# A change to a kernel

A Trainium2 kernel in raw Bass. Each change is traced through the code before it is run; then its result is given, and at the end why.

## The inputs

From the reference program:

~~~python
kernel_name = 'mk_flamingo_gated_d1_seqx_r2_9e9e82'
~~~

The reference program's inputs, by name, type and shape:

~~~text
x: float32 [32, 256, 512]
ctx_1024: float32 [32, 256, 512]
g_xattn: float32 [1]
g_ffn: float32 [1]
L0_xattn_w_q: float32 [512, 512]
L0_xattn_b_q: float32 [512]
L0_xattn_w_k: float32 [512, 512]
L0_xattn_b_k: float32 [512]
L0_xattn_w_v: float32 [512, 512]
L0_xattn_b_v: float32 [512]
L0_xattn_w_o: float32 [512, 512]
L0_xattn_b_o: float32 [512]
L0_ffn_weight: float32 [512, 512]
L0_ffn_bias: float32 [512]
~~~

## The kernel

This version passes the check below. Parts that the changes do not touch are left out, as marked.

~~~python
from contextlib import ExitStack
import concourse.bass as bass
from concourse import mybir
F32 = mybir.dt.float32
F32R = mybir.dt.float32r
BF16 = mybir.dt.bfloat16
F8 = mybir.dt.float8e4
ALU = mybir.AluOpType
ACT = mybir.ActivationFunctionType
AX = mybir.AxisListType
P = 128
HEADS = 16
LN_EPS = 1e-5
FP6_MAX = 7.5
SCALE_MIN = 1e-30
FP6_BLOCK = 32
MASKED = 1e37
GRID = 2.0 ** -6
TIE = 2.0 ** -20
SLOTS = HEADS
GROUP = 4
PT_LAG = 3
AV_HEADS = 2 * GROUP
AV_SLOTS = (11, 3)
AV_STEPS = (2, 3)
LAGS = {("q", 0): 1, ("q", 1): 2, ("k", 0): 1, ("k", 1): 1, ("v", 0): 1, ("v", 1): 2, ("o", 0): 3, ("o", 1): 3,
        ("f", 0): 4, ("f", 1): 4, ("dT", 0): 4, ("dT", 1): 4, ("xT", 0): 1, ("xT", 1): 1}
SLOT_WORK = ("q1 q1 q1", "dT0 q1 v1", "v1 v1 v1", "dT1", "f0 f0 f0", "f0 f1 f1", "f1 f1", "xT0 xT1 o0 o0", "o0 o0 o1",
             "o1 o1 o1", "k0 k0 k0", "k0", "q0 q0 q0 q0", "v0 v0 v0", "v0 k1 k1", "k1 k1")
SLOT_WORK_1 = ("", "k0 k0 k0", "k0", "", "", "xT0", "xT1", "", "", "q0", "q0 q0 q0", "v0", "v0 v0 v0", "k1 k1 k1", "k1", "")
LAST_O = ((1, ("dT", 0)), (4, ("dT", 1)), (4, ("o", 0)), (5, ("o", 1)), (9, ("f", 0)), (10, ("f", 1)))
BANKS = 4
WAKING = (12, 16)
PARTS = {"cT": 1, "xT": 1, "dT": 1, "q": 4, "k": 4, "v": 4, "o": 4, "f": 4}
WEIGHT_SLOTS = {"k": (1, (0, 0, 0, 0)), "q": (1, (4, 4, 4, 4)), "v": (1, (6, 9, 9, 9)), "o": (1, (10, 12, 12, 13)),
                "f": (1, (13, 14, 14, 14))}
BIAS_SLOT = 1
ADD_SLOT = 14
WSCALE_SLOT = 8
ROUND_SLOT = 11
STAGES = 5
XB_SLOTS = (5, 6)
LN1_SLOT = SLOTS - 2
XN_SLOT = 1
QUAD = 32
TURN_SLOTS = (3, 5)
TURN_SLOTS_1 = (12, 13)
X_RING = 5
P_RING = 4
def fused_kernel(nc, x, ctx_in, g_xattn, g_ffn, w_q, b_q, w_k, b_k, w_v, b_v, w_o, b_o, w_f, b_f, out):
    B, S, D = x.shape
    T = S // P
    KC = D // P
    DK = D // HEADS
    NB = D // FP6_BLOCK
    NQ = P // QUAD
    SCALE = -float(DK) ** -0.5
    STEPS = B + STAGES - 1
    WEIGHTS = "kqvof"
    w_dram = dict(zip(WEIGHTS, (w_k, w_q, w_v, w_o, w_f)))
    STACK_DMAS = 3 * GROUP // 2
    assert T == 2 and GROUP * DK == P and KC * GROUP == HEADS
    def live(b):
        return not isinstance(b, int) or 0 <= b < B
    def units_of(slot_work):
        return [(s, (name[:-1], int(name[-1]))) for s, names in enumerate(slot_work) for name in names.split()]
# ... lines 67 to 87 left out
    def at(i, n):
        return isinstance(i, int) and i == n
    def some(n):
        return not isinstance(n, int) or n > 0
    with ExitStack() as es:
        def sb(name, shape, dt=F32):
            return es.enter_context(nc.sbuf_tensor(name, shape, dt))
        def pb(name):
            return es.enter_context(nc.psum_tensor(name, [P, 512], F32))
        def sem(name):
            return es.enter_context(nc.semaphore(name))
# ... lines 99 to 109 left out
        add_f = sb("add_f", [P, D])
        xs_yz = sb("xs_yz", [P, X_RING + 1, T, D])
        xs, yz = xs_yz[:, :X_RING], xs_yz[:, X_RING]
        c_quads = sb("c_quads", [P, T * NQ, P])
        c_rows = c_quads[:, :, :].rearrange("p (t n) d -> p t (n d)", t=T)
        cols = sb("cols", [P, T, KC, P])
        xn = sb("xn", [P, T, D])
        aT_hi = sb("aT_hi", [P, KC, S], F32R)
        aT_lo = sb("aT_lo", [P, KC, S], F32R)
        cT_hi = sb("cT_hi", [P, 2, KC, S], F32R)
        cT_lo = sb("cT_lo", [P, 2, KC, S], F32R)
        q_hi = sb("q_hi", [P, 2, S], F32R)
        q_lo = sb("q_lo", [P, 2, S], F32R)
        k_hi = sb("k_hi", [P, 2, S], F32R)
        k_lo = sb("k_lo", [P, 2, S], F32R)
        q_stack = sb("q_stack", [3 * DK, HEADS, S], F32R)
        k_stack = sb("k_stack", [3 * DK, HEADS, S], F32R)
        vs = sb("vs", [P, 2, T, D])
        all_probs = sb("all_probs", [P, P_RING + AV_HEADS, 3 * P])
        probs = all_probs[:, :P_RING, :]
        probsT = all_probs[:, P_RING:, :]
        neg_max = sb("neg_max", [P, 2, T, HEADS])
        den = sb("den", [P, 2, T, HEADS])
        rden = sb("rden", [P, 2, T, HEADS])
        oT_hi = sb("oT_hi", [P, KC, S], F32R)
        oT_lo = sb("oT_lo", [P, KC, S], F32R)
        y8 = sb("y8", [P, T, D], F8)
        stats1 = sb("stats1", [P, T, 6])
# ... lines 138 to 178 left out
        x_in = sem("x_in")
        c_in = sem("c_in")
        out_moved = sem("out_moved")
        stacked = {k: [[sem(f"{k}_stacked{n}_{e}") for e in range(2)] for n in range(2)] for k in "qk"}
# ... lines 183 to 189 left out
        turned = sem("turned")
        done = {k: sem(f"{k}_done") for k in ("xT", "cT", "dT", "q", "k", "v", "o", "f")}
        hi_ok = {k: sem(f"{k}_hi_ok") for k in ("xT", "cT", "dT", "q", "k", "oT")}
        left = {k: sem(f"{k}_left") for k in ("xT", "cT", "dT", "q", "k", "v", "o", "f")}
# ... lines 194 to 211 left out
        def batch_of(t, b):
            return t[bass.ds(b, 1), :, :].rearrange("o (t p) d -> p (o t) d", p=P)
        def wide(a, n):
            return a.unsqueeze(2).to_broadcast([P, a.shape[1], n])
        def blocks(a):
            return a.rearrange("p (n w) -> p n w", w=FP6_BLOCK)
        def column(b):
            return b.rearrange("(c p) -> p c", p=P)
        def across(b):
            return b.partition_broadcast(P)
        def for_steps(step):
            for i in range(STEPS):
                step(i, i)
        def weight_chunks(i, slot):
            for n, w in enumerate(WEIGHTS):
                for c, its_slot in enumerate(WEIGHT_SLOTS[w][1]):
                    if at(i, WEIGHT_SLOTS[w][0]) and slot == its_slot:
                        yield KC * n + c, w, c
        def place(ph, lag):
            return (ph - lag) % X_RING
        def side(ph, lag):
            return (ph - lag) % 2
        def transposed_head(i, s):
            lag = 2 if s >= PT_LAG else 3
            return lag, i - lag, (s - PT_LAG) % SLOTS
        def turn_slots(b):
            return TURN_SLOTS_1 if b == 1 else TURN_SLOTS if b > 1 else ()
        def finished(i, s, ago=1):
            n = SLOTS * i + s - ago
            for kind, half, b, part in work.get((n // SLOTS, n % SLOTS), ()):
                if part == PARTS[kind] - 1:
                    yield kind, half, b
        def bank_of(kind, half, b):
            return proj[place_of[kind, half, b] % BANKS]
        def bank_before(kind, half, b):
            n = place_of[kind, half, b] - BANKS
            return taken[n] if n >= 0 else None
        block = es.enter_context(nc.Block())
        @block.sync
        def _(sp):
            def load_weight(w):
                for n, arrived in enumerate(raw_in[w]):
                    cols = slice(n * D // 2, (n + 1) * D // 2)
                    sp.dma_start(raw[w][:, :, cols],
                                 w_dram[w][:, cols].rearrange("(c p) d -> p c d", p=P)).then_inc(arrived, 16)
            def load_first():
                sp.dma_start(c_rows, batch_of(ctx_in, 0)).then_inc(c_in, 16)
                load_weight("k")
                sp.dma_start(xs[:, 0, :, :], batch_of(x, 0)).then_inc(x_in, 16)
                load_weight("q")
                for t, src in ((gates[:, 0:1], g_xattn), (gates[:, 1:2], g_ffn)):
                    sp.dma_start(t, across(src)).then_inc(small_in, 16)
                for t, src in ((bias_q, b_q), (bias_k, b_k), (bias_v, b_v)):
                    sp.dma_start(t[:, :], column(src), allow_slow_non_contiguous=True).then_inc(small_in, 16)
                load_weight("v")
                for n, arrived in enumerate(raw_in["f"]):
                    sp.dma_start(raw["f"][:, 2 * n:2 * n + 2, :],
                                 w_f[n * S:(n + 1) * S, :].rearrange("(c p) d -> p c d", p=P)).then_inc(arrived, 16)
                for t, src in ((add_o, b_o), (add_f, b_f)):
                    sp.dma_start(t[:, :], across(src)).then_inc(added_in, 16)
                sp.wait_ge(wT_done, KC * (WEIGHTS.index("q") + 1))
                load_weight("o")
            def context(b):
                for g in range(NQ):
                    sp.dma_start(c_quads[g * QUAD:(g + 1) * QUAD, :, :],
                                 ctx_in[b, :, g * P:(g + 1) * P].rearrange("(n l) d -> l n d", l=QUAD)).then_inc(
                                     c_in, 16)
            def stack(kind, b, pair):
                dst, sources = (q_stack, (q_hi, q_lo, q_hi)) if kind == "q" else (k_stack, (k_hi, k_hi, k_lo))
                for j in range(GROUP):
                    for r, src in enumerate(sources):
                        h = 2 * GROUP * pair + j
                        sp.dma_start(dst[r * DK:(r + 1) * DK, h:h + GROUP + 1:GROUP, :].bitcast(F32),
                                     src[j * DK:(j + 1) * DK, :, :].bitcast(F32)).then_inc(
                                         stacked[kind][pair][j // 2], 16)
            def step(i, ph):
                if at(i, 0):
                    load_first()
                elif live(i):
                    if i == 1:
                        sp.wait_ge(done["cT"], 2)
                    else:
                        sp.wait_ge(turned, 2 * (i - 1))
                    context(i)
                    if i == 1:
                        sp.wait_ge(xn_ok, 2)
                    elif 1 < i < X_RING:
                        sp.wait_ge(wT_done, KC * len(WEIGHTS))
                    elif i >= X_RING:
                        sp.wait_ge(out_moved, 16 * T * (i - X_RING + 1))
                    sp.dma_start(xs[:, place(ph, 0), :, :], batch_of(x, i)).then_inc(x_in, 16)
                if live(i - 2):
                    if some(n := HEADS * (i - 2)):
                        sp.wait_ge(max_ok, n)
                    sp.wait_ge(left["k"], 2 * (i - 2) + 2)
                    stack("k", i - 2, 1)
                if live(i - 2):
                    sp.wait_ge(left["q"], 2 * (i - 2) + 2)
                    stack("q", i - 2, 1)
                if live(i - 4):
                    for half in range(T):
                        sp.wait_ge(left["f"], 2 * (i - 4) + half + 1)
                        sp.dma_start(out[i - 4, half * P:(half + 1) * P, :], xs[:, place(ph, 4), half, :]).then_inc(
                            out_moved, 16)
                b = i - 1
                if live(b):
                    if some(b):
                        sp.wait_ge(max_ok, HEADS * (b - 1) + HEADS // 2)
                    sp.wait_ge(left["k"], 2 * b + 1)
                    stack("k", b, 0)
                    sp.wait_ge(left["q"], 2 * b + 1)
                    stack("q", b, 0)
            for_steps(step)
            sp.wait_ge(out_moved, 16 * T * B)
        @block.gpsimd
        def _(pool):
            nc.gpsimd.memset(ident[:, :], 0.0).then_inc(consts, 1)
            nc.gpsimd.memset(causal[:, :], 0.0).then_inc(consts, 1)
            nc.gpsimd.memset(minus_half[:, :], -0.5).then_inc(consts, 1)
            pool.wait_ge(consts, 3)
            nc.gpsimd.affine_select(out=ident[:, :], in_=ident[:, :], compare_op=ALU.not_equal, fill=1.0, base=0,
# ... lines 333 to 335 left out
            def divide(b, h, sd):
                pool.wait_ge(rden_ok, HEADS * b + h + 1)
                for t, cols in enumerate((slice(0, P), slice(P, 3 * P))):
                    p = probs[:, h % P_RING, cols]
                    last = nc.gpsimd.tensor_tensor(p, p, rden[:, sd, t, h:h + 1].to_broadcast([P, (1 + t) * P]),
                                                   ALU.mult)
                last.then_inc(div_ok, 1)
            def deviation(b, t):
                pool.wait_ge(va2, 2 * b + t + 1)
                nc.gpsimd.tensor_tensor(rstd2[:, t:t + 1], var2[:, t:t + 1], minus_half[:, t:t + 1],
                                        ALU.pow).then_inc(rs2, 1)
            def deviation_in(b):
                pool.wait_ge(va1, b + 1)
                nc.gpsimd.tensor_tensor(rstd1[:, :], var1[:, :], minus_half[:, :], ALU.pow).then_inc(rs1, 1)
            def scaled(b, t):
                pool.wait_ge(inv_ok, 2 * b + t + 1)
                nc.gpsimd.tensor_tensor(blocks(yz[:, t, :]), blocks(yz[:, t, :]),
                                        wide(blk_inv[:, t * NB:(t + 1) * NB], FP6_BLOCK),
                                        ALU.mult).then_inc(z_ok[t], 1)
            def dequantised(b, t):
                pool.wait_ge(ident_ok, 2)
                pool.wait_ge(y8_ok[t], b + 1)
                nc.gpsimd.tensor_tensor(blocks(yz[:, t, :]), blocks(y8[:, t, :]),
                                        wide(blk_up[:, t * NB:(t + 1) * NB], FP6_BLOCK),
                                        ALU.mult).then_inc(xd_ok, 1)
            def with_bias(b, t):
                pool.wait_ge(y_ok, 2 * b + t + 1)
                x1 = xs[:, b % X_RING, t, :]
                nc.gpsimd.tensor_tensor(x1, x1, add_f[:, :], ALU.add).then_inc(xf_ok, 1)
            def context_lo(b, t):
                pool.wait_ge(hi_ok["cT"], 2 * b + t + 1)
                tok = slice(t * P, (t + 1) * P)
                nc.gpsimd.tensor_tensor(cT_lo[:, b % 2, :, tok], cols[:, t, :, :], cT_hi[:, b % 2, :, tok].bitcast(F32),
                                        ALU.subtract).then_inc(left["cT"], 1)
            def step(i, ph):
                if at(i, 1):
                    pool.wait_ge(wscale_ok, 4)
                    nc.gpsimd.tensor_tensor(blocks(wf_rows), blocks(wf_rows), wide(wblk_inv, FP6_BLOCK),
                                            ALU.mult).then_inc(wz_ok, 1)
                    pool.wait_ge(w8_ok, 1)
                    nc.gpsimd.tensor_tensor(blocks(wf_rows), blocks(w8_rows), wide(wblk_up, FP6_BLOCK),
                                            ALU.mult).then_inc(wd_ok, 1)
                for s in range(SLOTS):
                    for t, turn_slot in enumerate(turn_slots(i)):
                        if s == turn_slot + 2 and live(i):
                            context_lo(i, t)
                    lag, h = (2, s - 1) if s else (3, SLOTS - 1)
                    if live(i - lag):
                        divide(i - lag, h, side(ph, lag))
                    if at(i, 2) and s == XB_SLOTS[0]:
                        pool.wait_ge(add_ok, 2)
                    if s in XB_SLOTS and live(i - 2):
                        pool.wait_ge(xn_ok, 2 * (i - 2) + 2)
                        xb = xs[:, place(ph, 2), XB_SLOTS.index(s), :]
                        nc.gpsimd.tensor_tensor(xb, xb, add_o[:, :], ALU.add).then_inc(xb_ok, 1)
                    if s == LN1_SLOT + 1 and i != 1 and live(i):
                        deviation_in(i)
                    if i == 2 and s == 0:
                        deviation_in(1)
                    for ago, stage in ((1, deviation), (4, scaled), (7, dequantised), (8, with_bias)):
                        for kind, half, of in finished(i, s, ago):
                            if kind == "o":
                                stage(of, half)
            for_steps(step)
        @block.tensor
        def _(pe):
# ... lines 402 to 404 left out
            def three(out, a_hi, a_lo, b_hi, b_lo, chunks=range(KC)):
                for c in chunks:
                    nc.tensor.matmul(out, a_hi(c), b_hi(c), start=c == 0, stop=False)
                    nc.tensor.matmul(out, a_hi(c), b_lo(c), start=False, stop=False)
                    last = nc.tensor.matmul(out, a_lo(c), b_hi(c), start=False, stop=c == KC - 1)
                return last
            def free_bank(kind, half, b):
                before = bank_before(kind, half, b)
                if before and before[0] == "av":
                    pe.wait_ge(olo_ok, 2 * before[2] + before[1] + 1)
                elif before and before[0] == "bias":
                    pe.wait_ge(add_ok, 1)
                elif before:
                    pe.wait_ge(left[before[0]], 2 * before[2] + before[1] + 1)
            def transpose_weight(u, w, c):
# ... lines 420 to 432 left out
                for m in range(KC):
                    last = nc.tensor.transpose(weight_ps[u % len(weight_ps)][:, m * P:(m + 1) * P],
                                               raw[w][:, m, cols], ident[:, :])
                last.then_inc(wT_done, 1)
            def bias_through_o():
                pe.wait_ge(bv_lo_ok, 1)
                pe.wait_ge(wlo_ok, KC * (WEIGHTS.index("o") + 1))
                free_bank("bias", 0, 0)
                three(bank_of("bias", 0, 0)[:, :], lambda c: oT_hi[:, c, 0:P], lambda c: oT_lo[:, c, 0:P],
                      lambda c: w_hi["o"][:, c, :], lambda c: w_lo["o"][:, c, :]).then_inc(addo_done, 1)
            def scores(b, h):
                n = HEADS * b + h
                bank = s_ps[h % 2]
                if h % 8 in (0, 2):
                    pe.wait_ge(stacked["q"][h // 8][h % 8 // 2], STACK_DMAS * 16 * (b + 1))
                    pe.wait_ge(stacked["k"][h // 8][h % 8 // 2], STACK_DMAS * 16 * (b + 1))
                if some(n - 1):
                    pe.wait_ge(max_ok, n - 1)
                nc.tensor.matmul(bank[:, P:3 * P], q_stack[:, h, P:S], k_stack[:, h, :], start=True, stop=True)
                nc.tensor.matmul(bank[:, 0:P], q_stack[:, h, 0:P], k_stack[:, h, 0:P], start=True,
                                 stop=True).then_inc(s_done, 1)
            def transpose_probs(b, h):
                pe.wait_ge(div_ok, HEADS * b + h + 1)
                if some(n := 8 * b + h // 2):
                    pe.wait_ge(pT_odd if h % 2 else pT_even, n)
                for m in range(3):
                    last = nc.tensor.transpose(pT_ps[h % 2][:, m * P:(m + 1) * P],
                                               probs[:, h % P_RING, m * P:(m + 1) * P], ident[:, :])
                last.then_inc(pT_done, 1)
            def weigh_values(b, r, sd):
                pe.wait_ge(pT_even, 8 * b + 4 * r + 4)
# ... lines 464 to 467 left out
                for half in range(2):
                    for kt in range(T):
                        for j in range(GROUP):
                            d = (AV_HEADS * r + GROUP * half + j) * DK
                            last = nc.tensor.matmul(
# ... lines 473 to 475 left out
                                stop=kt == T - 1, tile_position=(0, j * DK))
                last.then_inc(av_done, 1)
            def unit(kind, half, b, part):
                bank = bank_of(kind, half, b)
                if part == 0:
                    free_bank(kind, half, b)
                if part == 0 and at(b, 0) and kind in WEIGHTS:
                    pe.wait_ge(wlo_ok, KC * (WEIGHTS.index(kind) + 1))
                tok = slice(half * P, (half + 1) * P)
                if kind in ("xT", "cT", "dT"):
                    src = {"xT": xn, "cT": c_rows, "dT": yz}[kind]
                    if kind == "xT":
                        pe.wait_ge(xn_ok, 2 * b + half + 1)
                    elif kind == "cT":
                        pe.wait_ge(c_in, 16)
                    else:
                        pe.wait_ge(xd_ok, 2 * b + half + 1)
                    for c in range(KC):
                        cols = slice(c, D, KC) if kind == "cT" else slice(c * P, (c + 1) * P)
                        last = nc.tensor.transpose(bank[:, c * P:(c + 1) * P], src[:, half, cols], ident[:, :])
                elif kind in ("q", "k"):
                    m = part // 2
                    hi, lo, src = (aT_hi, aT_lo, "xT") if kind == "q" else (cT_hi[:, b % 2], cT_lo[:, b % 2], "cT")
                    if part == 0:
                        pe.wait_ge(left[src], 2 * b + 2)
                    cols = slice((2 * half + m) * P, (2 * half + m + 1) * P)
                    last = three(bank[:, m * S:(m + 1) * S],
                                 lambda c: w_hi[kind][:, c, cols], lambda c: w_lo[kind][:, c, cols],
                                 lambda c: hi[:, c, :], lambda c: lo[:, c, :],
                                 range(part % 2 * KC // 2, (part % 2 + 1) * KC // 2))
                else:
                    hi, lo, src = {"v": (cT_hi[:, b % 2], cT_lo[:, b % 2], "cT"), "o": (oT_hi, oT_lo, None),
                                   "f": (aT_hi, aT_lo, "dT")}[kind]
                    if part == 0 and kind == "o":
                        pe.wait_ge(olo_ok, 2 * b + 2)
                    elif part == 0:
                        pe.wait_ge(left[src], 2 * b + half + 1)
                    last = three(bank[:, :], lambda c: hi[:, c, tok], lambda c: lo[:, c, tok],
                                 lambda c: w_hi[kind][:, c, :], lambda c: w_lo[kind][:, c, :], (part,))
                if part == PARTS[kind] - 1:
                    last.then_inc(done[kind], 1)
            def step(i, ph):
                if at(i, 2):
                    pe.wait_ge(wlo_ok, len(WEIGHTS) * KC)
                    pe.wait_ge(add_ok, 1)
                for s in range(SLOTS):
                    if live(i - 2):
                        scores(i - 2, s)
                    for r in range(2):
                        if s == AV_SLOTS[r] and live(i - AV_STEPS[r]):
                            weigh_values(i - AV_STEPS[r], r, side(ph, AV_STEPS[r]))
                    lag, b, h = transposed_head(i, s)
                    if live(b):
                        transpose_probs(b, h)
                    for kind, half, of, part in work.get((i, s), ()):
                        unit(kind, half, of, part)
                    for chunk in weight_chunks(i, s):
                        transpose_weight(*chunk)
                    if at(i, 1) and s == ADD_SLOT:
                        bias_through_o()
            for_steps(step)
        @block.scalar
        def _(act):
            def weight_hi(u, w, c):
                act.wait_ge(wT_done, u + 1)
                nc.scalar.activation(w_hi[w][:, c, :], weight_ps[u % len(weight_ps)][:, :], ACT.Copy,
                                     scale=weight_scale[w]).then_inc(whi_ok, 1)
            def gates_and_biases():
                act.wait_ge(small_in, 16 * 5)
                nc.scalar.activation(gate[:, :], gates[:, :], ACT.Tanh).then_inc(gate_ok, 1)
                nc.scalar.activation(bias_q[:, :], bias_q[:, :], ACT.Copy, scale=SCALE).then_inc(gate_ok, 1)
                nc.scalar.activation(oT_hi[:, :, 0:P], wide(bias_v[:, :], P), ACT.Copy).then_inc(bv_hi_ok, 1)
                act.wait_ge(gate_ok, 2)
            def exponentials(b, h, sd):
                n = HEADS * b + h
                act.wait_ge(max_ok, n + 1)
                for t, cols in enumerate((slice(0, P), slice(P, 3 * P))):
                    last = nc.scalar.activation(probs[:, h % P_RING, cols], probs[:, h % P_RING, cols], ACT.Exp,
                                                scale=-1.0, bias=neg_max[:, sd, t, h:h + 1],
                                                accum_out=den[:, sd, t, h:h + 1])
                last.then_inc(p_ok, 1)
            def unit(kind, half, b):
                bank = bank_of(kind, half, b)
                if kind in ("o", "f"):
                    return
                act.wait_ge(done[kind], 2 * b + half + 1)
                if kind == "v":
                    if some(n := 2 * (b - 1)):
                        act.wait_ge(av_done, n)
                    nc.scalar.activation(vs[:, side(b, 0), half, :], bank[:, :], ACT.Copy).then_inc(left["v"], 1)
                elif kind in ("q", "k"):
                    if some(n := b + half):
                        for e in range(2):
                            act.wait_ge(stacked[kind][1 - half][e], STACK_DMAS * 16 * n)
                    dst, bias = (q_hi, bias_q) if kind == "q" else (k_hi, bias_k)
                    for m in range(2):
                        last = nc.scalar.activation(dst[:, m, :], bank[:, m * S:(m + 1) * S], ACT.Identity,
                                                    bias=bias[:, 2 * half + m:2 * half + m + 1])
                    last.then_inc(hi_ok[kind], 1)
                else:
                    dst = cT_hi[:, 0] if kind == "cT" else aT_hi
                    if kind == "cT":
                        pass
                    elif kind == "xT":
                        if some(n := 2 * (b - 3) + half + 1):
                            act.wait_ge(done["f"], n)
                    else:
                        act.wait_ge(done["q"], 2 * (min(b + 2, B - 1) if isinstance(b, int) else b + 2) + 2)
                    nc.scalar.activation(dst[:, :, half * P:(half + 1) * P],
                                         bank[:, :].rearrange("p (c k) -> p c k", c=KC),
                                         ACT.Copy).then_inc(hi_ok[kind], 1)
            def context_hi(b, t):
                act.wait_ge(turned, 2 * (b - 1) + t + 1)
                if some(n := 2 * (b - 1)):
                    act.wait_ge(done["k"], n)
                    act.wait_ge(done["v"], n)
                nc.scalar.activation(cT_hi[:, b % 2, :, t * P:(t + 1) * P], cols[:, t, :, :],
                                     ACT.Copy).then_inc(hi_ok["cT"], 1)
            def to_grid(b, t):
                act.wait_ge(gate_ok, 2)
                act.wait_ge(z_ok[t], b + 1)
                nc.scalar.activation(y8[:, t, :], yz[:, t, :], ACT.Copy, scale=GRID, bias=-TIE * GRID,
                                     saturate=False).then_inc(y8_ok[t], 1)
            def output_hi(b, r):
                act.wait_ge(av_done, 2 * b + r + 1)
                if some(n := 2 * b):
                    act.wait_ge(done["o"], n)
                nc.scalar.activation(oT_hi[:, 2 * r:2 * r + 2, :].rearrange("p m s -> p (m s)"),
                                     bank_of("av", r, b)[:, :],
                                     ACT.Copy).then_inc(hi_ok["oT"], 1)
            def step(i, ph):
                for s in range(SLOTS):
                    for kind, half, of in finished(i, s):
                        unit(kind, half, of)
                    for r in range(2):
                        if s == AV_SLOTS[r] + 1 and live(i - AV_STEPS[r]):
                            output_hi(i - AV_STEPS[r], r)
                    lag, b, h = transposed_head(i, s)
                    if live(b) and h % 2:
                        act.wait_ge(pT_done, HEADS * b + h + 1)
                        if some(n := 2 * b + h // AV_HEADS):
                            act.wait_ge(av_done, n)
                        nc.scalar.activation(probsT[:, h % AV_HEADS, :], pT_ps[1][:, 0:3 * P],
                                             ACT.Copy).then_inc(pT_odd, 1)
                    if live(i - 2):
                        exponentials(i - 2, s, side(ph, 2))
                    for t, turn_slot in enumerate(turn_slots(i)):
                        if s == turn_slot + 1 and live(i):
                            context_hi(i, t)
                    for chunk in weight_chunks(i, s - 1):
                        weight_hi(*chunk)
                    if at(i, 1) and s == BIAS_SLOT:
                        gates_and_biases()
                    if at(i, 1) and s == ROUND_SLOT:
                        act.wait_ge(wz_ok, 1)
                        nc.scalar.activation(w8_rows, wf_rows, ACT.Copy, scale=GRID, bias=-TIE * GRID,
                                             saturate=False).then_inc(w8_ok, 1)
                    for kind, half, of in finished(i, s, 6):
                        if kind == "o":
                            to_grid(of, half)
            for_steps(step)
        @block.vector
        def _(dve):
            def weight_lo(u, w, c):
                dve.wait_ge(whi_ok, u + 1)
                nc.vector.scalar_tensor_tensor(w_lo[w][:, c, :], weight_ps[u % len(weight_ps)][:, :], weight_scale[w],
                                               w_hi[w][:, c, :].bitcast(F32), ALU.mult,
                                               ALU.subtract).then_inc(wlo_ok, 1)
            def weight_scales():
                for arrived in raw_in["f"]:
                    dve.wait_ge(arrived, 16)
                nc.vector.tensor_reduce(wmax, blocks(wf_rows), AX.X, ALU.max,
                                        apply_absolute_value=True).then_inc(wscale_ok, 1)
                dve.wait_ge(wscale_ok, 1)
                nc.vector.tensor_scalar(wblk, wmax, 1.0 / FP6_MAX, SCALE_MIN, ALU.mult,
                                        ALU.max).then_inc(wscale_ok, 1)
                dve.wait_ge(wscale_ok, 2)
                nc.vector.reciprocal(wblk_inv, wblk).then_inc(wscale_ok, 1)
                nc.vector.tensor_scalar(wblk_up, wblk, 1.0 / GRID, None, ALU.mult).then_inc(wscale_ok, 1)
            def added():
                dve.wait_ge(added_in, 16 * 2)
                dve.wait_ge(addo_done, 1)
                nc.vector.scalar_tensor_tensor(add_o[:, :], add_o[:, :], gate[:, 0:1], bank_of("bias", 0, 0)[:, :], ALU.mult,
                                               ALU.add).then_inc(add_ok, 1)
                nc.vector.tensor_scalar(add_f[:, :], add_f[:, :], gate[:, 1:2], None, ALU.mult).then_inc(add_ok, 1)
            def bias_v_lo():
                dve.wait_ge(bv_hi_ok, 1)
                nc.vector.tensor_tensor(oT_lo[:, :, 0:P], wide(bias_v[:, :], P), oT_hi[:, :, 0:P].bitcast(F32),
                                        ALU.subtract).then_inc(bv_lo_ok, 1)
                dve.wait_ge(gate_ok, 2)
            def maxima(b, h, sd):
                n = HEADS * b + h
                if some(n - P_RING + 1):
                    dve.wait_ge(pT_done, n - P_RING + 1)
                dve.compute_val(n + 1)
                dve.wait_ge(ident_ok, 2)
                dve.wait_ge(s_done, n + 1)
                for t, cols in enumerate((slice(0, P), slice(P, 3 * P))):
                    last = nc.vector.tensor_tensor_reduce(
                        probs[:, h % P_RING, cols], s_ps[h % 2][:, cols], causal[:, (1 - t) * P:], 1.0, MASKED,
                        ALU.add, ALU.min, neg_max[:, sd, t, h:h + 1])
                last.then_inc(max_ok, 1)
            def moments(n, tiles, src, stats, mom, var, st, mo, va):
                for t in tiles:
                    last = nc.vector.bn_stats(stats[:, t, :], src[:, t, :])
                last.then_inc(st, 1)
                dve.wait_ge(ident_ok, 2)
                dve.wait_ge(st, n)
                for t in tiles:
                    last = nc.vector.bn_aggr(mom[:, t, :], stats[:, t, :])
                last.then_inc(mo, 1)
                dve.wait_ge(mo, n)
                nc.vector.tensor_scalar(var[:, tiles[0]:tiles[-1] + 1], mom[:, tiles[0]:tiles[-1] + 1, 1], LN_EPS, None,
                                        ALU.add).then_inc(va, 1)
            def unit(kind, half, b):
                bank = bank_of(kind, half, b)
                x1 = xs[:, b % X_RING]
                if kind in ("q", "k"):
                    dve.wait_ge(hi_ok[kind], 2 * b + half + 1)
                    hi, lo, bias = (q_hi, q_lo, bias_q) if kind == "q" else (k_hi, k_lo, bias_k)
                    for m in range(2):
                        last = nc.vector.scalar_tensor_tensor(
                            lo[:, m, :], bank[:, m * S:(m + 1) * S], bias[:, 2 * half + m:2 * half + m + 1],
                            hi[:, m, :].bitcast(F32), ALU.add, ALU.subtract)
                    last.then_inc(left[kind], 1)
                elif kind == "o":
                    dve.wait_ge(done["o"], 2 * b + half + 1)
                    dve.wait_ge(xb_ok, 2 * b + half + 1)
                    nc.vector.tensor_tensor(x1[:, half, :], bank[:, :], x1[:, half, :], ALU.add).then_inc(left["o"], 1)
                    dve.wait_ge(left["o"], 2 * b + half + 1)
                    moments(2 * b + half + 1, (half,), x1, stats2, mom2, var2, st2, mo2, va2)
                elif kind == "f":
                    dve.wait_ge(done["f"], 2 * b + half + 1)
                    dve.wait_ge(xf_ok, 2 * b + half + 1)
                    nc.vector.tensor_tensor(x1[:, half, :], bank[:, :], x1[:, half, :], ALU.add).then_inc(left["f"], 1)
                elif kind != "v":
                    dve.wait_ge(hi_ok[kind], 2 * b + half + 1)
                    hi, lo = (cT_hi[:, 0], cT_lo[:, 0]) if kind == "cT" else (aT_hi, aT_lo)
                    tok = slice(half * P, (half + 1) * P)
                    nc.vector.tensor_tensor(lo[:, :, tok], bank[:, :].rearrange("p (c k) -> p c k", c=KC),
                                            hi[:, :, tok].bitcast(F32), ALU.subtract).then_inc(left[kind], 1)
            def reciprocals(b, h, sd):
                dve.wait_ge(p_ok, HEADS * b + h + 1)
                nc.vector.reciprocal(rden[:, sd, :, h], den[:, sd, :, h]).then_inc(rden_ok, 1)
            def output_lo(b, r):
                dve.wait_ge(hi_ok["oT"], 2 * b + r + 1)
                nc.vector.tensor_tensor(oT_lo[:, 2 * r:2 * r + 2, :].rearrange("p m s -> p (m s)"),
                                        bank_of("av", r, b)[:, :],
                                        oT_hi[:, 2 * r:2 * r + 2, :].rearrange("p m s -> p (m s)").bitcast(F32),
                                        ALU.subtract).then_inc(olo_ok, 1)
            def normalise(b, t):
                dve.wait_ge(rs2, 2 * b + t + 1)
                if some(b):
                    dve.wait_ge(done["dT"], 2 * b + t - 1)
                nc.vector.tensor_scalar(yz[:, t, :], xs[:, b % X_RING, t, :], mom2[:, t, 0:1], rstd2[:, t:t + 1],
                                        ALU.subtract, ALU.mult).then_inc(y_ok, 1)
            def block_maxima(b, t):
                dve.wait_ge(y_ok, 2 * b + t + 1)
                nc.vector.tensor_reduce(amax[:, t * NB:(t + 1) * NB], blocks(yz[:, t, :]), AX.X,
                                        ALU.max, apply_absolute_value=True).then_inc(amax_ok, 1)
            def scales(b, t):
                own = slice(t * NB, (t + 1) * NB)
                dve.wait_ge(amax_ok, 2 * b + t + 1)
                nc.vector.tensor_scalar(blk[:, own], amax[:, own], 1.0 / FP6_MAX, SCALE_MIN, ALU.mult,
                                        ALU.max).then_inc(blk_ok, 1)
                dve.wait_ge(blk_ok, 2 * b + t + 1)
                nc.vector.reciprocal(blk_inv[:, own], blk[:, own])
                nc.vector.tensor_scalar(blk_up[:, own], blk[:, own], 1.0 / GRID, None,
                                        ALU.mult).then_inc(inv_ok, 1)
            def moments_in(b):
                dve.wait_ge(x_in, 16 * (b + 1))
                moments(b + 1, (0, 1), xs[:, b % X_RING], stats1, mom1, var1, st1, mo1, va1)
            def turn(b, t):
                dve.wait_ge(c_in, 16 + 16 * NQ * b)
                if b > 1:
                    dve.wait_ge(left["cT"], 2 * (b - 1) + t + 1)
                nc.vector.transpose(cols[:, t, :, :].rearrange("p c (n l) -> p n c l", l=QUAD),
                                    c_quads[:, t * NQ:(t + 1) * NQ, :].rearrange("p n (e c) -> p n c e",
                                                                                c=KC)).then_inc(turned, 1)
            def normal_rows(b, t):
                dve.wait_ge(rs1, b + 1)
                if some(n := 2 * b):
                    dve.wait_ge(done["xT"], n)
                nc.vector.tensor_scalar(xn[:, t, :], xs[:, b % X_RING, t, :], mom1[:, t, 0:1], rstd1[:, t:t + 1],
                                        ALU.subtract, ALU.mult).then_inc(xn_ok, 1)
            def step(i, ph):
                for s in range(SLOTS):
                    if live(i - 2):
                        maxima(i - 2, s, side(ph, 2))
                    lag, h = (2, s - 1) if s else (3, SLOTS - 1)
                    if live(i - lag):
                        reciprocals(i - lag, h, side(ph, lag))
                    for kind, half, of in finished(i, s):
                        unit(kind, half, of)
                    lag, b, h = transposed_head(i, s)
                    if live(b) and h % 2 == 0:
                        dve.wait_ge(pT_done, HEADS * b + h + 1)
                        if some(n := 2 * b + h // AV_HEADS):
                            dve.wait_ge(av_done, n)
                        nc.vector.tensor_copy(probsT[:, h % AV_HEADS, :], pT_ps[0][:, 0:3 * P]).then_inc(pT_even, 1)
                    if s == XN_SLOT and i > 1 and live(i - 1):
                        for t in range(T):
                            normal_rows(i - 1, t)
                    for r in range(2):
                        if s == AV_SLOTS[r] + 1 and live(i - AV_STEPS[r]):
                            output_lo(i - AV_STEPS[r], r)
                    for ago, stage in ((4, scales), (3, block_maxima), (2, normalise)):
                        for kind, half, of in finished(i, s, ago):
                            if kind == "o":
                                stage(of, half)
                    for t, turn_slot in enumerate(turn_slots(i)):
                        if s == turn_slot and live(i):
                            turn(i, t)
                    for chunk in weight_chunks(i, s - 1):
                        weight_lo(*chunk)
                    if at(i, 1) and s == ADD_SLOT - 1:
                        bias_v_lo()
                    if at(i, 1) and s == WSCALE_SLOT:
                        weight_scales()
                    if at(i, 1) and s == ADD_SLOT + 1:
                        added()
                    if s == LN1_SLOT and i > 1 and live(i):
                        moments_in(i)
                    if i == 1 and s == 1:
                        moments_in(0)
                        for t in range(T):
                            normal_rows(0, t)
                    if i == 1 and s == SLOTS - 1:
                        moments_in(1)
            for_steps(step)
_INS = ["x", "ctx_1024", "g_xattn", "g_ffn", "L0_xattn_w_q", "L0_xattn_b_q", "L0_xattn_w_k", "L0_xattn_b_k",
        "L0_xattn_w_v", "L0_xattn_b_v", "L0_xattn_w_o", "L0_xattn_b_o", "L0_ffn_weight", "L0_ffn_bias"]
def kernel(**inputs):
# ... lines 809 to 814 left out
    for name in _INS:
        a = _np.ascontiguousarray(inputs[name])
        arrays[f"in_{name}"] = a
        args.append(nc.dram_tensor(f"in_{name}", a.shape, _mybir.dt.from_np(a.dtype), kind="ExternalInput").ap())
    out = nc.dram_tensor("out", inputs["x"].shape, F32, kind="ExternalOutput").ap()
# ... lines 820 to 823 left out
~~~

## The check

Each version is built for the chip and then run in the instruction-level simulator with its race detector on. The run must end, and the outputs must be finite and agree with the reference within bounds. A version can fail by a data race, a semaphore race, a deadlock, NaN or inf, wrong values, a read of memory that it has not written, or a refusal by the build. The simulator fills memory that was never written with NaN and refuses most reads of bytes that still belong to an earlier tile.

## Change 1, to the kernel above

~~~diff
--- before.py
+++ after.py
@@ -44,7 +44,6 @@
 XN_SLOT = 1
 QUAD = 32
 TURN_SLOTS = (3, 5)
-TURN_SLOTS_1 = (12, 13)
 X_RING = 5
 P_RING = 4
 def fused_kernel(nc, x, ctx_in, g_xattn, g_ffn, w_q, b_q, w_k, b_k, w_v, b_v, w_o, b_o, w_f, b_f, out):
@@ -116,12 +115,12 @@
         xn = sb("xn", [P, T, D])
         aT_hi = sb("aT_hi", [P, KC, S], F32R)
         aT_lo = sb("aT_lo", [P, KC, S], F32R)
-        cT_hi = sb("cT_hi", [P, 2, KC, S], F32R)
-        cT_lo = sb("cT_lo", [P, 2, KC, S], F32R)
-        q_hi = sb("q_hi", [P, 2, S], F32R)
-        q_lo = sb("q_lo", [P, 2, S], F32R)
-        k_hi = sb("k_hi", [P, 2, S], F32R)
-        k_lo = sb("k_lo", [P, 2, S], F32R)
+        cT_hi = sb("cT_hi", [P, KC, S], F32R)
+        cT_lo = sb("cT_lo", [P, KC, S], F32R)
+        q_hi = sb("q_hi", [P, 2, 2, S], F32R)
+        q_lo = sb("q_lo", [P, 2, 2, S], F32R)
+        k_hi = sb("k_hi", [P, 2, 2, S], F32R)
+        k_lo = sb("k_lo", [P, 2, 2, S], F32R)
         q_stack = sb("q_stack", [3 * DK, HEADS, S], F32R)
         k_stack = sb("k_stack", [3 * DK, HEADS, S], F32R)
         vs = sb("vs", [P, 2, T, D])
@@ -235,7 +234,7 @@
             lag = 2 if s >= PT_LAG else 3
             return lag, i - lag, (s - PT_LAG) % SLOTS
         def turn_slots(b):
-            return TURN_SLOTS_1 if b == 1 else TURN_SLOTS if b > 1 else ()
+            return TURN_SLOTS if b > 0 and live(b) else ()
         def finished(i, s, ago=1):
             n = SLOTS * i + s - ago
             for kind, half, b, part in work.get((n // SLOTS, n % SLOTS), ()):
@@ -282,7 +281,7 @@
                     for r, src in enumerate(sources):
                         h = 2 * GROUP * pair + j
                         sp.dma_start(dst[r * DK:(r + 1) * DK, h:h + GROUP + 1:GROUP, :].bitcast(F32),
-                                     src[j * DK:(j + 1) * DK, :, :].bitcast(F32)).then_inc(
+                                     src[j * DK:(j + 1) * DK, pair, :, :].bitcast(F32)).then_inc(
                                          stacked[kind][pair][j // 2], 16)
             def step(i, ph):
                 if at(i, 0):
@@ -290,9 +289,7 @@
                 elif live(i):
                     if i == 1:
                         sp.wait_ge(done["cT"], 2)
-                    else:
-                        sp.wait_ge(turned, 2 * (i - 1))
-                    context(i)
+                        context(1)
                     if i == 1:
                         sp.wait_ge(xn_ok, 2)
                     elif 1 < i < X_RING:
@@ -308,6 +305,9 @@
                 if live(i - 2):
                     sp.wait_ge(left["q"], 2 * (i - 2) + 2)
                     stack("q", i - 2, 1)
+                if i > 1 and live(i):
+                    sp.wait_ge(turned, 2 * (i - 1))
+                    context(i)
                 if live(i - 4):
                     for half in range(T):
                         sp.wait_ge(left["f"], 2 * (i - 4) + half + 1)
@@ -365,7 +365,7 @@
             def context_lo(b, t):
                 pool.wait_ge(hi_ok["cT"], 2 * b + t + 1)
                 tok = slice(t * P, (t + 1) * P)
-                nc.gpsimd.tensor_tensor(cT_lo[:, b % 2, :, tok], cols[:, t, :, :], cT_hi[:, b % 2, :, tok].bitcast(F32),
+                nc.gpsimd.tensor_tensor(cT_lo[:, :, tok], cols[:, t, :, :], cT_hi[:, :, tok].bitcast(F32),
                                         ALU.subtract).then_inc(left["cT"], 1)
             def step(i, ph):
                 if at(i, 1):
@@ -376,9 +376,9 @@
                     nc.gpsimd.tensor_tensor(blocks(wf_rows), blocks(w8_rows), wide(wblk_up, FP6_BLOCK),
                                             ALU.mult).then_inc(wd_ok, 1)
                 for s in range(SLOTS):
-                    for t, turn_slot in enumerate(turn_slots(i)):
-                        if s == turn_slot + 2 and live(i):
-                            context_lo(i, t)
+                    for t, turn_slot in enumerate(turn_slots(i - 1)):
+                        if s == turn_slot + 2:
+                            context_lo(i - 1, t)
                     lag, h = (2, s - 1) if s else (3, SLOTS - 1)
                     if live(i - lag):
                         divide(i - lag, h, side(ph, lag))
@@ -495,7 +495,7 @@
                         last = nc.tensor.transpose(bank[:, c * P:(c + 1) * P], src[:, half, cols], ident[:, :])
                 elif kind in ("q", "k"):
                     m = part // 2
-                    hi, lo, src = (aT_hi, aT_lo, "xT") if kind == "q" else (cT_hi[:, b % 2], cT_lo[:, b % 2], "cT")
+                    hi, lo, src = (aT_hi, aT_lo, "xT") if kind == "q" else (cT_hi, cT_lo, "cT")
                     if part == 0:
                         pe.wait_ge(left[src], 2 * b + 2)
                     cols = slice((2 * half + m) * P, (2 * half + m + 1) * P)
@@ -504,7 +504,7 @@
                                  lambda c: hi[:, c, :], lambda c: lo[:, c, :],
                                  range(part % 2 * KC // 2, (part % 2 + 1) * KC // 2))
                 else:
-                    hi, lo, src = {"v": (cT_hi[:, b % 2], cT_lo[:, b % 2], "cT"), "o": (oT_hi, oT_lo, None),
+                    hi, lo, src = {"v": (cT_hi, cT_lo, "cT"), "o": (oT_hi, oT_lo, None),
                                    "f": (aT_hi, aT_lo, "dT")}[kind]
                     if part == 0 and kind == "o":
                         pe.wait_ge(olo_ok, 2 * b + 2)
@@ -564,16 +564,16 @@
                         act.wait_ge(av_done, n)
                     nc.scalar.activation(vs[:, side(b, 0), half, :], bank[:, :], ACT.Copy).then_inc(left["v"], 1)
                 elif kind in ("q", "k"):
-                    if some(n := b + half):
+                    if some(b):
                         for e in range(2):
-                            act.wait_ge(stacked[kind][1 - half][e], STACK_DMAS * 16 * n)
+                            act.wait_ge(stacked[kind][half][e], STACK_DMAS * 16 * b)
                     dst, bias = (q_hi, bias_q) if kind == "q" else (k_hi, bias_k)
                     for m in range(2):
-                        last = nc.scalar.activation(dst[:, m, :], bank[:, m * S:(m + 1) * S], ACT.Identity,
+                        last = nc.scalar.activation(dst[:, half, m, :], bank[:, m * S:(m + 1) * S], ACT.Identity,
                                                     bias=bias[:, 2 * half + m:2 * half + m + 1])
                     last.then_inc(hi_ok[kind], 1)
                 else:
-                    dst = cT_hi[:, 0] if kind == "cT" else aT_hi
+                    dst = cT_hi if kind == "cT" else aT_hi
                     if kind == "cT":
                         pass
                     elif kind == "xT":
@@ -586,10 +586,9 @@
                                          ACT.Copy).then_inc(hi_ok[kind], 1)
             def context_hi(b, t):
                 act.wait_ge(turned, 2 * (b - 1) + t + 1)
-                if some(n := 2 * (b - 1)):
-                    act.wait_ge(done["k"], n)
-                    act.wait_ge(done["v"], n)
-                nc.scalar.activation(cT_hi[:, b % 2, :, t * P:(t + 1) * P], cols[:, t, :, :],
+                act.wait_ge(done["k"], 2 * b)
+                act.wait_ge(done["v"], 2 * b)
+                nc.scalar.activation(cT_hi[:, :, t * P:(t + 1) * P], cols[:, t, :, :],
                                      ACT.Copy).then_inc(hi_ok["cT"], 1)
             def to_grid(b, t):
                 act.wait_ge(gate_ok, 2)
@@ -619,9 +618,9 @@
                                              ACT.Copy).then_inc(pT_odd, 1)
                     if live(i - 2):
                         exponentials(i - 2, s, side(ph, 2))
-                    for t, turn_slot in enumerate(turn_slots(i)):
-                        if s == turn_slot + 1 and live(i):
-                            context_hi(i, t)
+                    for t, turn_slot in enumerate(turn_slots(i - 1)):
+                        if s == turn_slot + 1:
+                            context_hi(i - 1, t)
                     for chunk in weight_chunks(i, s - 1):
                         weight_hi(*chunk)
                     if at(i, 1) and s == BIAS_SLOT:
@@ -695,8 +694,8 @@
                     hi, lo, bias = (q_hi, q_lo, bias_q) if kind == "q" else (k_hi, k_lo, bias_k)
                     for m in range(2):
                         last = nc.vector.scalar_tensor_tensor(
-                            lo[:, m, :], bank[:, m * S:(m + 1) * S], bias[:, 2 * half + m:2 * half + m + 1],
-                            hi[:, m, :].bitcast(F32), ALU.add, ALU.subtract)
+                            lo[:, half, m, :], bank[:, m * S:(m + 1) * S], bias[:, 2 * half + m:2 * half + m + 1],
+                            hi[:, half, m, :].bitcast(F32), ALU.add, ALU.subtract)
                     last.then_inc(left[kind], 1)
                 elif kind == "o":
                     dve.wait_ge(done["o"], 2 * b + half + 1)
@@ -710,7 +709,7 @@
                     nc.vector.tensor_tensor(x1[:, half, :], bank[:, :], x1[:, half, :], ALU.add).then_inc(left["f"], 1)
                 elif kind != "v":
                     dve.wait_ge(hi_ok[kind], 2 * b + half + 1)
-                    hi, lo = (cT_hi[:, 0], cT_lo[:, 0]) if kind == "cT" else (aT_hi, aT_lo)
+                    hi, lo = (cT_hi, cT_lo) if kind == "cT" else (aT_hi, aT_lo)
                     tok = slice(half * P, (half + 1) * P)
                     nc.vector.tensor_tensor(lo[:, :, tok], bank[:, :].rearrange("p (c k) -> p c k", c=KC),
                                             hi[:, :, tok].bitcast(F32), ALU.subtract).then_inc(left[kind], 1)
@@ -783,9 +782,9 @@
                         for kind, half, of in finished(i, s, ago):
                             if kind == "o":
                                 stage(of, half)
-                    for t, turn_slot in enumerate(turn_slots(i)):
-                        if s == turn_slot and live(i):
-                            turn(i, t)
+                    for t, turn_slot in enumerate(turn_slots(i - 1)):
+                        if s == turn_slot:
+                            turn(i - 1, t)
                     for chunk in weight_chunks(i, s - 1):
                         weight_lo(*chunk)
                     if at(i, 1) and s == ADD_SLOT - 1:
~~~

### Trace

1. The hunks, in order.
 - `TURN_SLOTS_1` is removed.
 - `cT_hi`/`cT_lo` lose their batch dimension. `q_hi`, `q_lo`, `k_hi`, `k_lo` gain a half dimension.
 - `turn_slots` gives (3, 5) for every live b > 0.
 - `stack` reads `src[..., pair, :, :]`.
 - SP: `context(1)` stays in place. For i > 1 the `turned` wait and `context(i)` move behind the pair 1 stacks.
 - Pool: `context_lo` is indexed without `b % 2` and runs for i - 1.
 - PE: "k" and "v" operands come from the single cT.
 - ACT: the q/k guard becomes `stacked[kind][half][e]` at 96*b, the destination is indexed by half, and `context_hi` waits `done` k and v at 2*b and runs for i - 1.
 - DVE: `lo`/`hi` are indexed by half, cT is single, and `turn` runs for i - 1.

2. Space and shapes. HEADS = 16 with GROUP*DK = 128 gives DK = 32, D = 512, KC = 4, S = 256. Each cT buffer falls from 8192 to 4096 bytes per partition, so the two drop 8192. Each of the four q/k buffers grows from 2048 to 4096, which adds 8192. The net is zero. The stack source is [32, 2, 256], and `dst[..., h:h + GROUP + 1:GROUP, :]` is also [32, 2, 256]. Lines 138 to 178 are left out, so overlays declared there are not judged.

3. Does single cT lose data before its last reader? Readers of batch b-1 are k0, v0 and k1 (lag 1, step b) and v1 (lag 2, step b+1, one part in slot 1 and three in slot 2). `context_hi(b)` runs in step b+1 at slots 4 and 6, after `act.wait_ge(done["k"], 2 * b)` and `act.wait_ge(done["v"], 2 * b)`. For b = 1 both values are 2: k0 and k1 of batch 0 in step 1, v0 in step 1, v1 in step 2 slot 2. For b = 5 the value is 10, meaning both halves of batches 0 to 4. The Trainium skill's TensorE page states that matmuls complete in program order, so the increment on a unit's last matmul covers its earlier reads. The `done` waits close the question for `cT_hi`.

4. Does `cT_lo` have its own guard? Pool waits `hi_ok["cT"]` at 2*b + t + 1, which ACT reaches only after a write behind those `done` waits. The PE readers of batch b-1 are therefore finished.

5. What of the non-PE readers of `cT_hi`? Pool's `context_lo(b-1, t)` reads it. ACT waits `turned` at 2*(b-1) + t + 1, and `turn(b, t)` for b > 1 waits `left["cT"]` at 2*(b-1) + t + 1, the increment of exactly that `context_lo`. For b = 1 the reader is DVE's `unit` for batch 0; `done["k"]` at 2 follows PE's wait on `left["cT"]` at 2. The same `left` wait covers `cols`: ACT's read precedes `hi_ok`, which precedes Pool's read. No access is left unordered.

6. Could increments of `left["cT"]` mix between DVE (batch 0) and Pool? Pool's first one needs `hi_ok` at 3, whose ACT instruction waits `done["k"]` at 2, after PE has observed `left["cT"]` at 2. They are ordered.

7. Do new consumers see new data in time? In step 2, `turn(1)` is at slots 3 and 5, `context_hi(1)` at 4 and 6, `context_lo(1)` at 5 and 7. k0 for batch 1 starts at slot 10 and waits `left["cT"]` at 4. At i = B the turn is for B-1, and at i = B+1 `live(b)` yields nothing. At i = 0 and 1 the argument is -1 and 0, so also nothing.

8. q/k buffers: ACT now waits, for half h of batch b, on `stacked[kind][h]` at 96*b, with six DMAs per semaphore (two j, three sources). All reads of that half for batches up to b-1 have then landed. DVE's `lo` follows `hi_ok`. DVE's previous read of `hi` is ordered too, since SP stacked only after `left[kind]`. The dropped `[1 - half]` wait guarded a shared buffer that is now split.

9. Could two batches' DMAs mix on one `stacked` semaphore? The pair 0 stack of batch b waits `left` at 2*b + 1, whose chain passes ACT's wait on both e at 96*b. Pair 1 goes through `left` at 2*b + 2 likewise. The skill's DMA page warns about sharing a semaphore while DMAs are in flight; here the previous batch's full count is observed before the next issue. The stack destinations keep their `max_ok` waits.

10. `context(i)`: it waits `turned` at 2*(i-1), so batch i-1's reads of `c_quads` are over. `turn(i-1)` itself waited `c_in` at 16 + 64*(i-1), so the next four increments cannot help an older wait. For i = 2, `turned` is 2, reached in step 2 slot 5.

11. Does the x load lose protection, now that it no longer follows `turned`? For i >= 3, SP's preceding step ended on `left["q"]` at 2*(i-2) + 1, for q0 finishing in slot 12 of step i-1, so DVE was at slot 13. In the old code that was already past the turns at slots 3 and 5, making the removed wait redundant. For i = 2, `wT_done` at 20 remains: every weight has left its raw buffer. For i >= 5, `out_moved` at 32*(i-4) protects the ring place of batch i-5. `x_in` ordering between successive loads never came from `turned`, because `moments_in` follows the turns. transpose_weight is partly left out, but the diff touches none of its printed waits.

12. Deadlock around SP in step i? It first needs `left["k"]` at 2*(i-2) + 2 (k1, drained at slot 0) and `left["q"]` likewise (q1 finishes in slot 1, drained at slot 2), then `turned` at slot 5. DVE up to slot 5 needs scores of heads 0 to 5, pair 0, stacked at SP's step i-1 end. The turn needs `context(i-1)`, issued in SP step i-1, and Pool's preceding `context_lo`, a step earlier. No SP item behind the wait is needed by then.

13. Deadlock around ACT slot 4? It waits for DVE slot 3 and PE slot 2; v1's drain by ACT is at slot 3, ahead. PE slot 2 needs the division of head 15 of the old batch, done by Pool at slot 0. Pool's new stall at slot 5 needs only ACT slot 4. PE at slot 5 transposes head 2, which Pool divided at slot 3. These links run to earlier slots. SP's out DMA and pair 0 stack come later but are first needed by the next step, or by ACT units whose stacks are from the step before.

14. Weighing: the riskiest access is ACT's overwrite of the single `cT_hi` while v1 of the previous batch still reads it. `act.wait_ge(done["v"], 2 * b)` closes it, and PE reaches that count two slots earlier without needing ACT's later work. No fault follows from the printed lines; only unseen overlays remain. The forecast is a pass.

Verdict before the run: it passes the check (chance of passing: 90 in 100).

### Result

The version failed with a semaphore race.

~~~text
SemaphoreRace: DVE (I-21441) waits for semaphore $126 x_in >= 32, which can be met by SP (I-78) (incremented it to 32) and also by SP (I-106) (incremented it to 48): on hardware the wait may pass after either.
~~~

## Trying a fix

DVE's `x_in` wait for 32 is `moments_in(1)`, step 1 slot 15. SP's I-78 loads x of batch 1, I-106 x of batch 2. Nothing makes the latter follow DVE's wait or batch 1's landing. Before the change, ACT's k1 unit of batch 0 waited for pair 0 stacks issued behind x of batch 1; `hi_ok["k"]` carried that to DVE. `if some(b):` skips that wait. Later, k0 of batch 1 awaited `stacked[kind][1]`, issued behind x of batch 2; `stacked[kind][half]` names stacks issued before it, so `left["k"]` no longer orders load 3 behind load 2. SP can observe each previous load itself. Waiting before every x load covers all batches and keeps the split buffers free of the old cross-half wait.

~~~diff
--- before.py
+++ after.py
@@ -297,4 +297,5 @@
                     elif i >= X_RING:
                         sp.wait_ge(out_moved, 16 * T * (i - X_RING + 1))
+                    sp.wait_ge(x_in, 16 * i)
                     sp.dma_start(xs[:, place(ph, 0), :, :], batch_of(x, i)).then_inc(x_in, 16)
                 if live(i - 2):
~~~

Loads 0 to i - 1 add exactly 16 * i, so SP issues load i only after every increment that DVE's wait counts. An increment ordered after the counted ones is safe, even if DVE has not yet waited. The awaited load is already issued and needs nothing later from SP, so no deadlock follows. No space or count changes. The remaining risk is another ordering that the old cross-half wait supplied, perhaps through left-out lines. Chance of passing: 86 in 100.

The patched version passed the check.

The run confirms that SP's own wait on `x_in` before each load removes the race; the patched version was not run on a chip. It cures the reported fault, load 2 unordered against load 1. At i = 1 the wait adds nothing, since `xn_ok` at 2 already implies that load 0 landed. One sentence of the try is false: `left["k"]` at 3 still orders load 3 behind load 2. In step 2, PE's `scores(0, 8)` waits in slot 8 for the pair 1 stacks of batch 0, which are issued behind load 2, and k0 of batch 1 comes after that wait in slots 10 and 11. The patch keeps the split buffers.

## Why change 1 failed

The rule, from the Trainium skill's DMA page: when DMAs in flight share a semaphore, a wait for an intermediate count does not by itself prove that the earlier one landed, because a later DMA's engines can fill it while earlier data is still stale. `moments_in` could then read stale rows of `xs`; this was not run on a chip. For DVE's wait the protection before was ACT's k1 wait on the pair 0 stacks queued behind load 1, carried to DVE by `hi_ok["k"]` at 2 ahead of its `x_in` wait.

The trace in hindsight. Step 11 found no lost protection for the x load, and stopped short at: "`x_in` ordering between successive loads never came from `turned`, because `moments_in` follows the turns." That sentence is true, but it shows only that `turned` was no protection. Whether any line made one load complete before the next was issued was never asked. SP's waits between the loads at i = 1 and i = 2 are `left["k"]` at 1, `left["q"]` at 1 and `wT_done` at 20. The first two are met by DVE before slot 15 of step 1, and no printed line puts the third behind DVE's wait or the landing of batch 1's load.

Step 8 treated the `[1 - half]` wait as guarding only the shared buffer, though it also made ACT wait for DMAs issued after an x load. Step 9 tested the DMA page's warning on `stacked` alone and step 10 followed the counts of `c_in`; neither was done for `x_in`. Step 14's "only unseen overlays remain" was therefore false as well: the fault was no overlay. In the patched version SP's wait on `x_in` stands before each load after the first.

To carry over. When a change drops or moves waits around DMAs that share one counting semaphore with a wait below the final total, find for each next DMA what puts it after the previous one's full count or after the consumer's wait, or what shows the consumer before its wait that the previous one landed. A removed buffer guard may have carried that order indirectly.
